# A change to a kernel

A Trainium2 kernel in raw Bass. Each change is traced through the code before it is run; then its result is given, and at the end why.

## The inputs

From the reference program:

~~~python
kernel_name = 'mk_seq_postln_d1_jaxref_r4_c45933'
_drawn_inputs = setup_inputs
def setup_inputs(seed: int=0):
    np.random.seed(seed)
    _w = jnp.asarray
    def _L0_attn_setup():
        import jax, jax.numpy as jnp
        import numpy as np
        K_FACTOR = 0.5
        key = jax.random.key(seed)
        k1, k2, k3, k4 = jax.random.split(key, 4)
        B, S, H, I = (1, 512, 1024, 2752)
        x = jax.random.normal(k1, (B, S, H), dtype=jnp.float32)
        w_gate = jax.random.normal(k2, (I, H), dtype=jnp.float32) * 0.02
        w_up = jax.random.normal(k3, (I, H), dtype=jnp.float32) * 0.02
        w_down = jax.random.normal(k4, (H, I), dtype=jnp.float32) * 0.02
        return {'x': x, 'w_gate': w_gate, 'w_up': w_up, 'w_down': w_down}
    _L0_attn_in = _L0_attn_setup()
    def _L0_ffn_setup():
        import jax, jax.numpy as jnp
        import numpy as np
        LORA_SCALING = 1.0 / 2.0
        def _qlora_linear(x, wq, A, B):
            w = jnp.tile(wq, (1, 4))
            base = x @ w.T
            lora = x @ A.T @ B.T
            return base + lora * LORA_SCALING
        key = jax.random.key(seed)
        ks = jax.random.split(key, 10)
        d, h, r = (1024, 2752, 2)
        return {'x': jax.random.normal(ks[0], (16, 1, d), dtype=jnp.float32), 'w1q': jax.random.normal(ks[1], (h, d // 4), dtype=jnp.float32) * 0.02, 'a1': jax.random.normal(ks[2], (r, d), dtype=jnp.float32) * 0.02, 'b1': jax.random.normal(ks[3], (h, r), dtype=jnp.float32) * 0.02, 'w3q': jax.random.normal(ks[4], (h, d // 4), dtype=jnp.float32) * 0.02, 'a3': jax.random.normal(ks[5], (r, d), dtype=jnp.float32) * 0.02, 'b3': jax.random.normal(ks[6], (h, r), dtype=jnp.float32) * 0.02, 'w2q': jax.random.normal(ks[7], (d, h // 4), dtype=jnp.float32) * 0.02, 'a2': jax.random.normal(ks[8], (r, h), dtype=jnp.float32) * 0.02, 'b2': jax.random.normal(ks[9], (d, r), dtype=jnp.float32) * 0.02}
    _L0_ffn_in = _L0_ffn_setup()
    _d = {'L0_attn_x': _L0_attn_in['x'], 'L0_attn_w_gate': _L0_attn_in['w_gate'], 'L0_attn_w_up': _L0_attn_in['w_up'], 'L0_attn_w_down': _L0_attn_in['w_down'], 'L0_ffn_w1q': _L0_ffn_in['w1q'], 'L0_ffn_a1': _L0_ffn_in['a1'], 'L0_ffn_b1': _L0_ffn_in['b1'], 'L0_ffn_w3q': _L0_ffn_in['w3q'], 'L0_ffn_a3': _L0_ffn_in['a3'], 'L0_ffn_b3': _L0_ffn_in['b3'], 'L0_ffn_w2q': _L0_ffn_in['w2q'], 'L0_ffn_a2': _L0_ffn_in['a2'], 'L0_ffn_b2': _L0_ffn_in['b2']}
    _x0 = _d['L0_attn_x']
    _d['L0_attn_x'] = jax.random.normal(jax.random.fold_in(jax.random.key(seed), 1), (2, 1024, 1024), dtype=_x0.dtype)
    del _x0
    return _d
def setup_inputs(seed=0):
    import zlib
    import numpy as np
    out = dict(_drawn_inputs(seed))
    spreads = {}
    factors = {'L0_ffn_a1': 8.0,
     'L0_ffn_b1': 8.0,
     'L0_ffn_a3': 8.0,
     'L0_ffn_b3': 8.0,
     'L0_ffn_a2': 8.0,
     'L0_ffn_b2': 8.0}
    for name, (base, spread) in spreads.items():
        noise = np.random.default_rng([zlib.crc32(name.encode()), seed]).standard_normal(out[name].shape)
        drawn = base * np.exp(spread * noise) if base else spread * noise
        out[name] = jnp.asarray(drawn.astype(out[name].dtype))
    for name, factor in factors.items():
        out[name] = (out[name] * factor).astype(out[name].dtype)
    return out
~~~

## The kernel

This version passes the check below. Parts that the changes do not touch are left out, as marked.

~~~python
from contextlib import ExitStack
import concourse.bass as bass
from concourse import mybir
F32 = mybir.dt.float32
F32R = mybir.dt.float32r
I8 = mybir.dt.int8
I32 = mybir.dt.int32
ALU = mybir.AluOpType
ACT = mybir.ActivationFunctionType
AX = mybir.AxisListType
P = 128
TOK, H, I = 2048, 1024, 2752
TB = 512
NB = TOK // TB
NT = TB // P
# ... lines 16 to 20 left out
assert sum(WIDTHS) == I
# ... lines 22 to 35 left out
YC = NC - Y_ROWS
J_Y = next(j for j in range(NJ) if SETS[j][-1] >= YC)
J_ORDER = list(range(J_Y, NJ)) + list(range(J_Y - 1, -1, -1))
# ... lines 39 to 46 stand in the diff
IQ = I // Q4
CQ = -(-IQ // P)
LASTQ = IQ - (CQ - 1) * P
PAIR = 2 * LASTQ
R = 2
LORA = 0.5
STEPS = (CQ - 1) * Q4 + Q4 // 2
IB = (CQ - 1) * Q4 * P + Q4 // 2 * PAIR
T2 = PAIR
LR = T2 + R
assert T2 % 32 == 0 and LR <= P
NW2 = 2 * CQ
UP = 32
QUAD = (0, UP, 2 * UP, 3 * UP)
LX = QUAD[-1] + 3 * R
PAIRS = STEPS // 2
# ... lines 63 to 71 stand in the diff
    twos = {2: (0, 1), 3: (2, 3)}
    ones = {2: (0,), 3: (1,), 4: (2,), 5: (3,)}
    return [(j, k, (twos if b == 0 or j == NJ - 1 else ones).get(k, ())) for j, k in at if 0 <= k < GROUPS + 2]
# ... lines 75 to 100 left out
class Steps:
# ... lines 102 to 115 left out
    def end(self, per, count):
        assert self.n == per, (self.n, per)
        base, n = self.outer.pop()
# ... lines 119 to 125 stand in the diff
            return ctx.enter_context(nc.semaphore(name))
        room = 212600
        arena = ctx.enter_context(nc.sbuf_tensor("arena", [P, room], I8))
        start = nc.sbuf_base - room if nc.sbuf_base >= room else 0
        at = {"next": start}
        def sb(name, shape, dt, size, offset=None):
            n = size
            for d in shape[1:]:
                n *= d
            o = at["next"] if offset is None else offset
            if offset is None:
                at["next"] = -(-(o + n) // 32) * 32
                assert at["next"] <= start + room, (name, at["next"] - start)
            at[name] = o
            return nc.alloc_sbuf_tensor_at(name, shape, dt, offset=o)
# ... lines 141 to 154 left out
        junkd = sb("junkd", [P, I], I8, 1)
        junka = sb("junka", [P, I // 2], I8, 1)
        ident = sb("ident", [P, P], F32, 4)
# ... lines 158 to 178 left out
        mv = sb("mv", [P, NT, 2], F32, 4)
        ve = sb("ve", [P, NT], F32, 4)
# ... lines 181 to 187 stand in the diff
        assert at["scr"] + 5 * H <= at["mags"]
        over = {"at": at["v"]}
        def put(name, shape, dt):
            n = 4
            for d in shape[1:]:
                n *= d
            o = over["at"]
            over["at"] = -(-(o + n) // 32) * 32
            return sb(name, shape, dt, 4, offset=o)
        w2h = put("w2h", [P, CQ, H], F32R)
        b13 = put("b13", [P, IB], F32R)
        a13s = put("a13s", [P, KH, LX], F32)
        a2raw = put("a2raw", [P, STEPS, R], F32)
        split_b = put("split_b", [P, 2], F32)
        split_x = put("split_x", [P, 2], F32)
        rep = put("rep", [P, 2, NT, P], F32)
        assert over["at"] <= at["hTh"]
        over["at"] = at["xTh"]
        w2l = put("w2l", [P, CQ, H], F32R)
        w2_in_place = sb("w2_in_place", [P, CQ, H], F32, 4, offset=at["w2l"])
        xa = put("xa", [P, 2, H], F32)
        assert over["at"] <= at["wh"]
        over["at"] = at["hTh"]
        xsh = put("xsh", [P, 2, KQ, TB], F32R)
        xsl = put("xsl", [P, 2, KQ, TB], F32R)
        lx = put("lx", [P, 2, TB], F32R)
        acc = put("acc", [P, 2, R, TB], F32)
        assert over["at"] <= at["y"]
        over["at"] = at["hTl"]
        hq0h = put("hq0h", [P, CQ, TB], F32R)
        hq0l = put("hq0l", [P, CQ, TB], F32R)
        hq1h = put("hq1h", [P, CQ, TB], F32R)
        w13l = put("w13l", [P, 2, 2, 512], F32R)
        assert over["at"] <= at["xTh"]
        over["at"] = at["wh"]
        hq1l = put("hq1l", [P, CQ, TB], F32R)
        w13h = put("w13h", [P, 2, 2, 512], F32R)
        assert over["at"] <= at["sgn"]
        hqh, hql = (hq0h, hq1h), (hq0l, hq1l)
        fold = (sb("fold0", [P, CQ, TB], F32, 4, offset=at["hq0l"]), sb("fold1", [P, CQ, TB], F32, 4, offset=at["hq1l"]))
        w13_in_place = sb("w13_in_place", [P, 2, 2, 512], F32, 4, offset=at["w13l"])
        ya = (sb("ya0", [P, 2, H], F32, 4, offset=at["w13l"]), sb("ya1", [P, 2, H], F32, 4, offset=at["w13h"]))
# ... lines 230 to 236 stand in the diff
        over["at"] = at["sgn"]
        braw = put("braw", [P, IB], F32)
        assert over["at"] <= at["ident"]
        over["at"] = at["scr"]
        rest = put("rest", [P, TB], F32)
        sel = put("sel", [P, R, LR], F32)
        assert over["at"] <= at["mags"]
        halves = sb("halves", [P, KH // 2, P], F32, 4, offset=at["rest"])
        def down_done(name, h):
            c = (at[name] - at[h]) // (TB * 4)
            assert c <= YC
# ... lines 248 to 250 left out
        psum = ctx.enter_context(nc.psum_tensor("banks", [P, 8, 512], F32))
        banks = [psum[:, i, :] for i in range(8)]
# ... lines 253 to 265 left out
        d_done, d_evac = sem("d_done"), sem("d_evac")
        probe, signs = sem("probe"), sem("signs")
        flag_ready = sem("flag_ready")
        x_in, ve_ready, rstd_ready, nb_ready, norm_done, x1_out = (
            sem("x_in"), sem("ve_ready"), sem("rstd_ready"), sem("nb_ready"), sem("norm_done"), sem("x1_out"))
        xa_in = [sem(f"xa_in{i}") for i in range(2)]
        small_in, b_zero, b_in, b_ready, sel_ready = (
            sem("small_in"), sem("b_zero"), sem("b_in"), sem("b_ready"), sem("sel_ready"))
        l_fold = sem("l_fold")
        w13_hi, w13_lo, w13_used = sem("w13_hi"), sem("w13_lo"), sem("w13_used")
        x1t_done, x1t_ready, t1_done, l_ready = sem("x1t_done"), sem("x1t_ready"), sem("t1_done"), sem("l_ready")
        gg_done, uu_done, s_done, h_done, f_done = (
            sem("gg_done"), sem("uu_done"), sem("s_done"), sem("h_done"), sem("f_done"))
        xs_ready = sem("xs_ready")
        a_in, tok_done, xf_out, xf_in = sem("a_in"), sem("tok_done"), sem("xf_out"), sem("xf_in")
        xt_in = [sem(f"xt_in{i}") for i in range(2)]
        rep_ready, xf_turned, xs0_hi, xs0_ready = sem("rep_ready"), sem("xf_turned"), sem("xs0_hi"), sem("xs0_ready")
# ... lines 283 to 286 left out
        passed_dve, passed_pool, passed_pe, passed_sp = (
            sem("passed_dve"), sem("passed_pool"), sem("passed_pe"), sem("passed_sp"))
# ... lines 289 to 309 left out
        def _(sp):
            def load(n, src, cols):
                if n >= RING:
                    sp.wait_ge(pe_used, n - RING + 1)
                sp.sem_inc(passed_sp, 1)
                sp.dma_start(w_in_place[:, ring(n, cols)], src).then_inc(raw_in[n % RING], 16)
            def load_gu(w, base, i):
                load(base + i, w[i, :, 0:width(i // KH)], width(i // KH))
            def load_x(b, k):
                if b:
                    sp.wait_ge(pe_used, gate_at(b) - KH + k + 1)
                sp.sem_inc(passed_sp, 1)
                sp.dma_start(x_in_place[:, k, :], xT[b, :, k * TB:(k + 1) * TB]).then_inc(x_raw[k], 16)
            def send_squares(b, n):
                for j, k, back in sent_at(b, n):
                    o, m = SETS[j][0] * TB, len(SETS[j]) * P
                    bounce = turning[b, j, :, 0:GROUPS * m]
                    if k == 0:
                        sp.wait_ge(squares_done, NT * (NJ * b + j + 1))
                        sp.sem_inc(passed_sp, 1)
                        sp.dma_start(bounce, squares[:, o:o + GROUPS * m]).then_inc(t_out, 16)
                    if back:
                        sp.wait_ge(t_out, 16 * (NJ * b + j + 1))
                        sp.sem_inc(passed_sp, 1)
# ... lines 334 to 337 left out
            def load_a_row(b, c):
                sp.wait_ge(squares_done, NT * NJ * b)
                sp.sem_inc(passed_sp, 1)
                sp.dma_start(v[:, c, I - H:I], arow[:, c, :]).then_inc(a_in, 16)
            def load_tokens(b, t):
                n = NT * b + t
                sp.wait_ge(x1_out, 16 * NT * (b + 1))
                if n >= 2:
                    sp.sem_inc(passed_sp, 1)
                    sp.wait_ge(xf_out, 16 * (n - 1))
                sp.sem_inc(passed_sp, 1)
                sp.dma_start(xt[n % 2][:, :], x1[b, :, t, :]).then_inc(xt_in[n % 2], 16)
            def store_folded(b, t):
                n = NT * b + t
# ... lines 352 to 369 stand in the diff
                        send_squares(b - 1, NG + i)
                    if b == 0 and i < KH // 2:
# ... lines 372 to 385 left out
            def x_tiles(b):
                sp.wait_ge(pe_used, down_at(b) + Y_USED)
                sp.sem_inc(passed_sp, 1)
# ... lines 389 to 406 left out
            def load_b(g, half):
                sp.wait_ge(b_zero, 1)
                for i, src in ((0, b1), (1, b3)):
                    r0 = UP * (2 * half + i) + R * g
# ... lines 411 to 428 stand in the diff
                    sp.wait_ge(w13_used, n - 1)
                else:
                    sp.wait_ge(pe_used, LAST_D + Y_USED)
                if h and p < 2:
                    sp.sem_inc(passed_sp, 1)
                    sp.wait_ge(out_done, 16 * NT * (2 * h - 1))
                for w in range(2):
                    sp.sem_inc(passed_sp, 1)
                    sp.dma_start(w13_in_place[:, n % 2, w, :], w13[p, w, :, :]).then_inc(w13_in[n % 2][w], 16)
            def load_y(b):
                if b % 2 == 0:
                    sp.wait_ge(w13_used, PAIRS * (b // 2 + 1))
                    sp.sem_inc(passed_sp, 1)
                    for i in range(2):
                        sp.dma_start(ya[i][:, :, :], x1[b, :, 2 * i:2 * i + 2, :]).then_inc(y_in[0], 16)
                else:
                    if b == 1:
                        sp.wait_ge(x1_out, 16 * NT * NB)
                    else:
                        sp.wait_ge(out_done, 16 * NT * (b - 1))
                    sp.sem_inc(passed_sp, 1)
                    sp.dma_start(y[:, :, :], x1[b, :, :, :]).then_inc(y_in[1], 16)
# ... lines 451 to 456 stand in the diff
                    load_w2((d - 5) // 2)
                if 12 <= d < 18:
# ... lines 459 to 466 stand in the diff
                load_13(0, p)
# ... lines 468 to 482 stand in the diff
        @block.gpsimd
        def _(pool):
            nc.gpsimd.memset(ident[:], 0.0).then_inc(pool_s, 1)
            pool.wait_ge(pool_s, 1)
            nc.gpsimd.affine_select(out=ident[:], in_=ident[:], compare_op=ALU.not_equal, fill=1.0, base=0,
# ... lines 488 to 492 left out
            def less(hi, lo, landed, done):
                nc.gpsimd.tensor_tensor(lo, landed, hi.bitcast(F32), ALU.subtract).then_inc(done, 1)
# ... lines 495 to 523 left out
            def inv_std(n, whole=slice(0, NT)):
                pool.wait_ge(ve_ready, n + 1)
                nc.gpsimd.tensor_tensor(rstd[:, whole], ve[:, whole], mhalf[:, whole], ALU.pow).then_inc(rstd_ready, 1)
# ... lines 527 to 532 left out
            for b in range(1, NB):
# ... lines 534 to 536 left out
                for i in range(NG):
                    low_gu(up_at(b), i)
                    if i == KH - 1:
                        inv_std(b - 1)
# ... lines 541 to 547 left out
            def low_13(h, p):
                n = PAIRS * h + p
# ... lines 550 to 552 left out
            def low_q(h, c, bb):
                rows = rows_of(c)
                pool.wait_ge(qh_done, FOLDS * h + 2 * c + bb + 1)
                nc.gpsimd.tensor_tensor(hql[bb][0:rows, c, :], fold[bb][0:rows, c, :], hqh[bb][0:rows, c, :].bitcast(F32),
                                        ALU.subtract).then_inc(ql_done, 1)
            def pairs(h):
# ... lines 559 to 566 stand in the diff
                        low_q(h, p // 2, 0)
# ... lines 568 to 573 stand in the diff
            pairs(1)
            inv_std(NB + 2)
            inv_std(2 * NB - 1, FRONT)
            inv_std(2 * NB, BACK)
        @block.scalar
        def _(act):
            st = Steps(act, act_s)
            def high(landed, count, hi, piece):
                act.wait_ge(landed, count)
                nc.scalar.copy(hi, piece).then_inc(hi_done, 1)
# ... lines 584 to 589 left out
            def high_x(b, k):
                act.wait_ge(x_raw[k], 16 * b + 16)
                nc.scalar.copy(xTh[:, k, :], x_in_place[:, k, :]).then_inc(x_hi, 1)
            def evac(b, j):
                if b >= 2 and j == J_A:
                    act.wait_ge(tok_done, NT * (b - 1))
                for t in range(NT):
# ... lines 597 to 603 left out
                    nc.scalar.activation(dst, banks[2 * t + j % 2][:, 0:width(j)], ACT.Silu).then_inc(g_freed, 1)
# ... lines 605 to 629 left out
            def turned(b, n):
                for j, g in cast_at(b, n):
                    if g == 0:
                        act.wait_ge(t_in[j % 2], 16 * GROUPS * (NJ // 2 * b + j // 2 + 1))
                    nc.scalar.copy(h_part(hTh, j, g), h_part(landed, j, g)).then_inc(t_hi, 1)
# ... lines 635 to 641 left out
            def norm(b):
                act.wait_ge(nb_ready, b + 1)
# ... lines 644 to 653 left out
            def norm_x1(b, t):
                norm_tile(t, y[:, t, :])
                send_tile(b, t, y[:, t, :], x1[b, :, t, :], x1_out)
            def norm_out(b, t):
                norm_tile(t, y_tile(b, t))
                send_tile(NB + b, t, y_tile(b, t), out[b, :, t, :], out_done)
            def copy_u(j):
                for t in range(NT):
# ... lines 662 to 665 left out
                    nc.scalar.copy(w0[:, in_chunk(j, t)], banks[2 * t + j % 2][:, 0:width(j)]).then_inc(u0_copied, 1)
# ... lines 667 to 707 left out
                down_then_up(b)
            for d in range(ND):
# ... lines 710 to 715 stand in the diff
                    e = d - (ND - NW2 - 2)
                    c, sl, rows = e // 2, slice((e % 2) * 512, (e % 2 + 1) * 512), rows2_of(e // 2)
                    act.wait_ge(w2_raw[e], 16)
                    nc.scalar.copy(w2h[0:rows, c, sl], w2_in_place[0:rows, c, sl]).then_inc(w2_hi, 1)
            def high_13(h, p):
                n = PAIRS * h + p
                for w in range(2):
                    act.wait_ge(w13_in[n % 2][w], 16 * (n // 2 + 1))
                    if n == 0 and w == 0:
                        act.wait_ge(pe_used, USED2)
# ... lines 726 to 732 stand in the diff
                    act.wait_ge(t1_done, i - 1)
                    act.wait_ge(l_fold, i - 1)
                for n in range(2):
                    nc.scalar.copy(x1T[:, i % 2, 4 * n:4 * n + 4, :].rearrange("p k t -> p (k t)"), banks[5 + n])\
                        .then_inc(x1t_ready, 1)
            def high_q(h, c, bb):
                rows = rows_of(c)
                act.wait_ge(f_done, FOLDS * h + 2 * c + bb + 1)
                nc.scalar.copy(hqh[bb][0:rows, c, :], fold[bb][0:rows, c, :]).then_inc(qh_done, 1)
            def pairs(h):
                for p in range(PAIRS):
                    if p < PAIRS - 1:
                        high_13(h, p + 1)
                    rows = rows_of(p // 2)
                    for bb in range(2):
                        s = number(h, p, bb)
                        if p == bb == 0:
# ... lines 750 to 756 stand in the diff
                        nc.scalar.activation(sg[0:rows, :, :], psum[0:rows, 4 * (s % 2):4 * (s % 2) + 2, :], ACT.Silu)\
                            .then_inc(s_done, 1)
                        if bb == 1 and ends(p):
# ... lines 760 to 778 stand in the diff
                        norm_out(b - 1, 2 * t)
                        norm_out(b - 1, 2 * t + 1)
# ... lines 781 to 783 left out
            for b in range(2):
                for k in range(KQ):
                    high_xf(b, k)
# ... lines 787 to 792 left out
            for n, tiles in ((2 * NB - 1, range(NT - 1)), (2 * NB, (NT - 1,))):
                act.wait_ge(nb_ready, n + 1)
                for t in tiles:
                    norm_out(NB - 1, t)
        @block.vector
        def _(dve):
# ... lines 799 to 822 left out
            def tokens(b, t):
                n = NT * b + t
                x = xt[n % 2]
                if t == 0:
                    dve.wait_ge(a_in, 16 * 2 * R * (b + 1))
                dve.wait_ge(xt_in[n % 2], 16 * (n // 2 + 1))
                for w in range(2):
                    for r in range(R):
                        st.done()
                        step(V.scalar_tensor_tensor(out=junkx[:, :], in0=x[:, :], scalar=1.0, in1=v[:, R * w + r, I - H:I],
                                                    op0=ALU.mult, op1=ALU.mult, accum_out=dots[:, b, t, w, r:r + 1]))
                st.done()
                step(V.tensor_tensor(x[:, 0:H // 2], x[:, 0:H // 2], x[:, H // 2:H], ALU.add))
                st.done()
                V.tensor_tensor(x[:, 0:HQ], x[:, 0:HQ], x[:, HQ:2 * HQ], ALU.add).then_inc(tok_done, 1)
# ... lines 838 to 971 left out
            def take_down(b1, n):
                dve.wait_ge(x_in, 16 * (b1 + 1))
                for t in range(NT):
# ... lines 975 to 979 left out
                    V.tensor_tensor(s, banks[2 * t + n][:, :], s, ALU.add).then_inc(d_evac, 1)
                dve.wait_ge(d_evac, 8 * b1 + 4 * (n + 1))
            def norm_sums(n, tile, tiles=range(NT), whole=slice(0, NT)):
                for t in tiles:
                    for i in range(2):
                        step(V.bn_stats(stats[:, t, i, :], tile(t)[:, i * 512:(i + 1) * 512]))
                    st.done_apart(passed_dve)
                    step(V.bn_aggr(mv[:, t, :], stats[:, t, :, :].rearrange("p n s -> p (n s)")))
                if tiles[-1] == whole.stop - 1:
                    st.done()
                    if n:
                        dve.wait_ge(norm_done, NT * min(n, 2 * NB - 1))
                        dve.sem_inc(passed_dve, 1)
                    V.tensor_scalar(ve[:, whole], mv[:, whole, 1], EPS, None, ALU.add).then_inc(ve_ready, 1)
            def norm_bias(n, whole=slice(0, NT)):
                dve.wait_ge(rstd_ready, n + 1)
                V.scalar_tensor_tensor(out=nbias[:, whole], in0=mv[:, whole, 0], scalar=-1.0, in1=rstd[:, whole], op0=ALU.mult,
                                       op1=ALU.mult).then_inc(nb_ready, 1)
# ... lines 998 to 1005 left out
            def take_up(b):
                masked(b, 0)
                for j in range(NJ):
                    for t in range(NT):
# ... lines 1010 to 1015 left out
                        V.tensor_tensor(s, banks[2 * t + j % 2][:, 0:width(j)], s, ALU.mult).then_inc(u_freed, 1)
# ... lines 1017 to 1023 left out
            def turn(b, j):
# ... lines 1025 to 1029 left out
                for t in range(NT):
                    dve.wait_ge(u_freed, 8 + 4 * NJ * b + 4 * j + t + 1)
                    src = w0[:, in_chunk(j, t)] if b == 0 else v[:, t, cols(j)]
# ... lines 1033 to 1043 left out
            def turned(b, j):
                for g in range(NT):
                    dve.wait_ge(t_hi, NT * (NJ * b + j) + g + 1)
                    V.tensor_tensor(h_part(hTl, j, g), h_part(landed, j, g), h_part(hTh, j, g).bitcast(F32),
                                    ALU.subtract).then_inc(t_lo, 1)
# ... lines 1049 to 1054 left out
            for k in range(KH):
                dve.wait_ge(x_hi, k + 1)
                V.tensor_tensor(xTl[:, k, :], x_in_place[:, k, :], xTh[:, k, :].bitcast(F32), ALU.subtract).then_inc(x_lo, 1)
# ... lines 1058 to 1073 left out
            for b in range(1, NB):
                if b > 1:
                    for j in range(NJ):
# ... lines 1077 to 1079 left out
                        if j < 2:
                            for t in (2 * j, 2 * j + 1):
                                tokens(b - 2, t)
                    dve.wait_ge(xf_out, 16 * NT * (b - 1))
                search(b)
                norm_sums(b - 1, lambda t: y[:, t, :])
                take_up(b)
            def fill(part, value):
                step(V.memset(part, value))
# ... lines 1089 to 1109 stand in the diff
            st.done()
# ... lines 1111 to 1124 stand in the diff
                if i:
                    dve.wait_ge(xs_ready, i)
                st.done()
                V.tensor_tensor(halves[:], x1T[:, i % 2, 0:KH // 2, :], x1T[:, i % 2, KH // 2:KH, :], ALU.add).then_inc(l_fold, 1)
                dve.wait_ge(l_fold, i + 1)
                step(V.tensor_tensor(xf[:], halves[:, 0:KQ, :], halves[:, KQ:2 * KQ, :], ALU.add))
                st.done()
                tt = slice(t * P, (t + 1) * P)
                step(V.tensor_copy(xsh[:, b % 2, :, tt], xf[:]))
# ... lines 1134 to 1143 stand in the diff
                step(V.tensor_scalar(rest[0:LX, :], bank[0:LX, :], split_x[0:LX, 0:1], None, ALU.mult))
                st.done()
                step(V.scalar_tensor_tensor(out=x, in0=x.bitcast(F32), scalar=split_x[0:LX, 1:2],
                                            in1=rest[0:LX, :], op0=ALU.mult, op1=ALU.add))
                st.done()
                dve.sem_inc(l_ready, 1)
            def pair(h, p, bb):
# ... lines 1151 to 1154 left out
                V.tensor_tensor(h2[0:rows, :, :], psum[0:rows, 4 * (s % 2) + 2:4 * (s % 2) + 4, :], sg[0:rows, :, :], ALU.mult)\
                    .then_inc(h_done, 1)
                dve.wait_ge(h_done, s + 1)
# ... lines 1158 to 1168 left out
                for i in range(2):
                    for r in range(R):
                        w, part = a2raw[0:rows, 2 * p + i, r:r + 1], acc[0:rows, bb, r, :]
# ... lines 1172 to 1182 left out
            def low_rank_h(b):
# ... lines 1184 to 1188 left out
                step(V.tensor_copy(hi, banks[4][T2:LR, :]))
                st.done()
                V.tensor_tensor(lo, banks[4][T2:LR, :], hi.bitcast(F32), ALU.subtract).then_inc(t2_ready, 1)
            def take_out(b, t):
                if t == 0:
                    dve.wait_ge(y_in[b % 2], (32, 16)[b % 2] * (b // 2 + 1))
                for n in range(2):
                    dve.wait_ge(e_done, 2 * NT * b + 2 * t + n + 1)
                    s = y_tile(b, t)[:, n * 512:(n + 1) * 512]
                    V.tensor_tensor(s, banks[2 * (t % 2) + n][:, :], s, ALU.add).then_inc(e_evac, 1)
            def pairs(h):
                for p in range(PAIRS):
                    for bb in range(2):
# ... lines 1202 to 1218 stand in the diff
                    if last and t == NT - 2:
                        norm_bias(n, FRONT)
                norm_bias(NB + b + last, BACK if last else slice(0, NT))
            for b in range(2):
                for k in range(KQ):
# ... lines 1224 to 1230 stand in the diff
                second(2 * h + 1)
        @block.tensor
        def _(pe):
# ... lines 1234 to 1238 left out
            def chunk(b, base, j, done, first_waits, takes_x=False):
                for i in range(KH):
# ... lines 1241 to 1245 left out
                    for t in range(NT):
# ... lines 1247 to 1249 left out
                        ins = three(banks[2 * t + j % 2][:, 0:width(j)], xTh[:, i, tt], xTl[:, i, tt], wh[:, w],
# ... lines 1251 to 1254 left out
            def silu_taken(b, n):
                pe.wait_ge(g_freed, 4 * NJ * (b + 1) + n)
                pe.sem_inc(passed_pe, 1)
            def copied(n):
                pe.wait_ge(u0_copied, n)
            def taken_up(b, n):
                pe.wait_ge(u_freed, 8 + 4 * NJ * b + n)
                pe.sem_inc(passed_pe, 1)
# ... lines 1263 to 1281 left out
            def up(b):
                def waits(j, t):
                    if j < 2:
                        pe.wait_ge(d_evac, 8 * (b - 1) + 4 * j + t + 1)
                        pe.sem_inc(passed_pe, 1)
# ... lines 1287 to 1289 left out
            def down(b, bank_waits):
                for d in range(ND):
# ... lines 1292 to 1294 left out
                    if n == 0 and j is not None:
                        pe.wait_ge(t_lo, NT * (NJ * b + j + 1))
                        pe.sem_inc(passed_pe, 1)
                    w = ring(down_at(b) + d)
                    for t in range(NT):
# ... lines 1300 to 1302 left out
                        dst, first, last = banks[2 * t + n][:, :], d < 2, d >= ND - 2
# ... lines 1304 to 1311 left out
            for i in range(24):
                nc.tensor.transpose(banks[7][:, 0:P], ident[:, :], ident[:, :])
# ... lines 1314 to 1320 left out
                down(b - 1, lambda t, n: silu_taken(b, 4 * n + t + 1))
                up(b)
# ... lines 1323 to 1354 stand in the diff
                                           start=k == 0, stop=k == KH - 1)
                ins.then_inc(t1_done, 1)
            def pair(h, p, bb):
                s, c, rows, n = number(h, p, bb), p // 2, rows_of(p // 2), PAIRS * h + p
                if p == 0 and h == 0:
                    pe.wait_ge(xs0_ready, KQ * (bb + 1))
                    if bb == 0:
                        pe.wait_ge(d_evac, 8 * NB)
                    else:
# ... lines 1364 to 1375 stand in the diff
                xh, xl = xsh[:, bb, :, :], xsl[:, bb, :, :]
                for w in range(2):
                    if bb == 0:
                        pe.wait_ge(w13_lo, 2 * n + w + 1)
                        pe.sem_inc(passed_pe, 1)
                    if p:
                        pe.wait_ge((s_done, h_done)[w], s - 1)
                        pe.sem_inc(passed_pe, 1)
                    for i in range(2):
                        if h and p == bb == 0:
                            pe.wait_ge(e_evac, 4 * NT - 3 + 2 * w + i)
                            pe.sem_inc(passed_pe, 1)
                        if h and p == 0 and bb == w == i == 1:
                            pe.wait_ge(l_ready, 4)
                            pe.sem_inc(passed_pe, 1)
                        if h == p == bb == i == 0 and w == 1:
                            pe.wait_ge(xs0_ready, 2 * KQ)
                            pe.sem_inc(passed_pe, 1)
                        dst = banks[4 * (s % 2) + 2 * w + i][0:rows, :]
# ... lines 1395 to 1400 left out
                if h == p == bb == 0:
                    pe.wait_ge(l_ready, 1)
                    pe.sem_inc(passed_pe, 1)
                for i in range(2):
                    mm = slice((2 * p + i) * P, (2 * p + i) * P + rows) if p < PAIRS - 1 else \
                        slice(2 * p * P + i * rows, 2 * p * P + (i + 1) * rows)
                    for w, done in enumerate((gg_done, uu_done)):
                        p0 = QUAD[2 * i + w]
                        nc.tensor.matmul(banks[4 * (s % 2) + 2 * w + i][0:rows, :], b13[p0:p0 + 3 * R, mm],
                                         lx[p0:p0 + 3 * R, bb, :], start=False, stop=True).then_inc(done, 1)
            def low_rank_h(b):
                pe.wait_ge(acc_ready, b + 1)
                pe.sem_inc(passed_pe, 1)
                if b % 2 == 0:
                    pe.wait_ge(s_done, number(b // 2, PAIRS - 1, 1) + 1)
                else:
                    pe.wait_ge(t2_ready, b)
                pe.sem_inc(passed_pe, 1)
                for r in range(R):
                    ins = nc.tensor.matmul(banks[4][0:LR, :], sel[:, r, :], acc[:, b % 2, r, :], start=r == 0, stop=r == R - 1)
                ins.then_inc(t2_done, 1)
            def down_2(b):
                h, bb = b // 2, b % 2
                def bank_waits(t):
                    if bb == 0 and t < 2:
                        pe.wait_ge(h_done, number(h, PAIRS - 1, 0) + 1)
                    else:
                        pe.wait_ge(e_evac, 2 * (NT * b + t - 1))
                    pe.sem_inc(passed_pe, 1)
                def product(t, n, c):
                    rows, w, tt = rows2_of(c), slice(n * 512, (n + 1) * 512), slice(t * P, (t + 1) * P)
                    ins = three(banks[2 * (t % 2) + n][:, :], hqh[bb][0:rows, c, tt], hql[bb][0:rows, c, tt], w2h[0:rows, c, w],
                                w2l[0:rows, c, w], c == 0, c == CQ - 1)
                    if c == CQ - 1:
                        ins.then_inc(e_done, 1)
                def all_but_last(t, n):
# ... lines 1437 to 1447 stand in the diff
                all_but_last(0, 0)
                all_but_last(0, 1)
# ... lines 1450 to 1455 left out
                pe.sem_inc(passed_pe, 1)
# ... lines 1457 to 1464 left out
                for t in range(2, NT):
# ... lines 1466 to 1468 left out
                    turn_next(t)
                    all_but_last(t, 1)
# ... lines 1471 to 1477 stand in the diff
            pe.wait_ge(w2_lo, NW2)
            for h in range(2):
                for p in range(PAIRS):
# ... lines 1481 to 1526 left out
    for at in (0, LASTQ):
# ... lines 1528 to 1546 left out
~~~

## The check

Each version is built for the chip and then run in the instruction-level simulator with its race detector on. The run must end, and the outputs must be finite and agree with the reference within bounds. A version can fail by a data race, a semaphore race, a deadlock, NaN or inf, wrong values, a read of memory that it has not written, or a refusal by the build. The simulator fills memory that was never written with NaN and refuses most reads of bytes that still belong to an earlier tile.

## Change 1, to the kernel above

~~~diff
--- before.py
+++ after.py
@@ -39,8 +39,8 @@
 D_ORDER = [c for j in J_ORDER for c in SETS[j][::-1]]
 Y_USED = 2 * (NC - SETS[J_Y][0])
 assert TAIL == P // 2 and sorted(D_ORDER) == list(range(NC))
-XF_BANKS = ((4, 6, 5), (2, 3, 7))
-FOLDED = [(0, 0), (0, 1), (1, 0), (1, 1), (0, 2), (1, 2)]
+XF_BANKS = ((4, 6, 5), (2, 3, 7), (5, 6, 7))
+FOLDED = [(0, 0), (0, 1), (1, 0), (1, 1), (0, 2), (1, 2), (2, 0), (2, 1), (2, 2)]
 Q4 = 4
 HQ = H // Q4
 KQ = HQ // P
@@ -63,9 +63,9 @@
 FOLDS = 2 * CQ
 SENT_0 = (16, 20, 24, 32, 36, 43)
 CAST_0 = (21, 25, 29, 37, 41, 47)
-A_AT = (8, 11, 12, 13)
-TOKENS_AT = (14, 15, 21, 24)
-STORE_AT = (19, 22, 30, 31)
+A_AT, A_LAST = (8, 11, 12, 13), (6, 8, 10, 12)
+TOKENS_AT, TOKENS_LAST = (14, 15, 21, 24), (13, 14, 20, 23)
+STORE_AT, STORE_LAST = (19, 22, 30, 31), (18, 21, 27, 28)
 def sent_at(b, n):
     first = SENT_0 if b == 0 else [KH * (j + 2) - 1 for j in range(NJ)]
     at = [(j, n - f) for j, f in enumerate(first)]
@@ -119,7 +119,7 @@
         self.base, self.n = base, n + per * count
 def program(nc, xT, xtok, wg, wu, wd, w13, w2, a13, arow, a2, b1, b3, out):
     x1 = nc.dram_tensor("x1", (NB, P, NT, H), F32, kind="Internal").ap()
-    folded = nc.dram_tensor("folded", (2, P, NT * HQ), F32, kind="Internal").ap()
+    folded = nc.dram_tensor("folded", (3, P, NT * HQ), F32, kind="Internal").ap()
     turning = nc.dram_tensor("turning", (NB, NJ, P, NT * CW), F32, kind="Internal").ap()
     with ExitStack() as ctx:
         def sem(name):
@@ -181,7 +181,7 @@
         mhalf = sb("mhalf", [P, NT], F32, 4)
         rstd = sb("rstd", [P, NT], F32, 4)
         nbias = sb("nbias", [P, NT], F32, 4)
-        dots = sb("dots", [P, 2, NT, 2, R], F32, 4)
+        dots = sb("dots", [P, NB - 1, NT, 2, R], F32, 4)
         xt = (sb("xt0", [P, H], F32, 4, offset=at["scr"]), sb("xt1", [P, H], F32, 4, offset=at["junkd"]))
         assert at["junkd"] + 4 * H <= at["ident"]
         junkx = sb("junkx", [P, H], I8, 1, offset=at["scr"] + 4 * H)
@@ -230,7 +230,8 @@
         over["at"] = at["sgn"]
         x1T = put("x1T", [P, 2, KH, P], F32)
         xf = put("xf", [P, KQ, P], F32)
-        assert over["at"] <= at["junkd"]
+        rep2 = put("rep2", [P, NT, P], F32)
+        assert over["at"] <= at["ident"]
         over["at"] = at["sgn"]
         sg = put("sg", [P, 2, TB], F32)
         h2 = put("h2", [P, 2, TB], F32)
@@ -352,18 +353,18 @@
                 sp.wait_ge(tok_done, n + 1)
                 sp.sem_inc(passed_sp, 1)
                 sp.dma_start(folded[b, :, t * HQ:(t + 1) * HQ], xt[n % 2][:, 0:HQ]).then_inc(xf_out, 16)
-            def tokens_at(b, i):
-                if i in A_AT:
-                    load_a_row(b, A_AT.index(i))
-                if i in STORE_AT:
-                    store_folded(b - 2, STORE_AT.index(i))
-                if i in TOKENS_AT:
-                    load_tokens(b - 2, TOKENS_AT.index(i))
+            def tokens_at(b, i, a_at, store_at, load_at):
+                if i in a_at:
+                    load_a_row(b, a_at.index(i))
+                if i in store_at:
+                    store_folded(b - 2, store_at.index(i))
+                if i in load_at:
+                    load_tokens(b - 2, load_at.index(i))
             def load_gate(b):
                 for i in range(NG):
                     load_gu(wg, gate_at(b), i)
                     if b >= 2:
-                        tokens_at(b, i)
+                        tokens_at(b, i, A_AT, STORE_AT, TOKENS_AT)
                     if b == 1:
                         send_squares(0, i)
                     if b >= 2:
@@ -411,18 +412,20 @@
                     sp.dma_start(braw[r0:r0 + R, :], src).then_inc(b_in, 16)
             def load_xa(b, t):
                 sp.wait_ge(x1_out, 16 * NT * (b + 1))
-                i = NT * (b - 2) + t
                 sp.sem_inc(passed_sp, 1)
-                if i < 2:
-                    sp.wait_ge(xf_turned, 6)
+                if t < 2:
+                    sp.wait_ge(xf_turned, (6, 9)[t])
                 else:
-                    sp.wait_ge(x1t_done, i - 1)
+                    sp.wait_ge(x1t_done, t - 1)
                 sp.sem_inc(passed_sp, 1)
-                sp.dma_start(xa[:, i % 2, :], x1[b, :, t, :]).then_inc(xa_in[i % 2], 16)
+                sp.dma_start(xa[:, (t + 1) % 2, :], x1[b, :, t, :]).then_inc(xa_in[t % 2], 16)
             def load_xf(b):
                 sp.wait_ge(xf_out, 16 * NT * (b + 1))
                 sp.sem_inc(passed_sp, 1)
-                sp.dma_start(xa[:, b, :], folded[b, :, :]).then_inc(xf_in, 16)
+                if b == 2:
+                    sp.wait_ge(xf_turned, 2)
+                    sp.sem_inc(passed_sp, 1)
+                sp.dma_start(xa[:, b % 2, :], folded[b, :, :]).then_inc(xf_in, 16)
             def load_13(h, p):
                 n = PAIRS * h + p
                 if n >= 2:
@@ -451,6 +454,7 @@
             for d in range(ND):
                 load_d(NB - 1, d)
                 send_squares(NB - 1, NG + d)
+                tokens_at(NB, d, A_LAST, STORE_LAST, TOKENS_LAST)
                 if d == 5:
                     sp.wait_ge(pe_used, LAST_D)
                 if 5 <= d < 5 + 2 * NW2 and d % 2:
@@ -459,8 +463,8 @@
                     load_b((d - 12) // 2, d % 2)
                 if d == 18:
                     load_small()
-                if d in (20, 22):
-                    load_xf((d - 20) // 2)
+                if d in (33, 35):
+                    load_xf((d - 33) // 2)
                 if d == 26:
                     x_tiles(NB - 1)
             for p in range(2):
@@ -468,15 +472,16 @@
             for h in range(2):
                 for p in range(2, PAIRS):
                     load_13(h, p)
-                    if p == PAIRS - 2:
-                        load_y(2 * h + 1)
-                if h == 0:
-                    load_xa(2, 0)
-                    load_xa(2, 1)
+                    if h == 0 and p == PAIRS - 2:
+                        load_xf(2)
+                    if h and p == PAIRS - 2:
+                        load_y(3)
                 load_y(2 * h)
                 if h == 0:
-                    for i in range(2, 2 * NT):
-                        load_xa(2 + i // NT, i % NT)
+                    load_xa(3, 0)
+                    load_y(1)
+                    for t in range(1, NT):
+                        load_xa(3, t)
                     for p in range(2):
                         load_13(1, p)
             sp.wait_ge(out_done, 16 * NT * NB)
@@ -559,8 +564,6 @@
                 for p in range(PAIRS):
                     if p < PAIRS - 1:
                         low_13(h, p + 1)
-                    if h == p == 0:
-                        inv_std(NB - 1)
                     if p and ends(p - 1):
                         low_q(h, (p - 1) // 2, 1)
                     if ends(p):
@@ -568,6 +571,7 @@
                 low_q(h, CQ - 1, 1)
             low_13(0, 0)
             pairs(0)
+            inv_std(NB - 1)
             inv_std(NB)
             low_13(1, 0)
             inv_std(NB + 1)
@@ -710,6 +714,7 @@
                 high_d(NB - 1, d)
                 turned(NB - 1, NG + d)
                 if d == 29:
+                    act.wait_ge(tok_done, 3 * NT)
                     act.wait_ge(b_in, 16 * 12)
                     nc.scalar.mul(b13[0:LX, :], braw[0:LX, :], LORA).then_inc(b_ready, 1)
                 if d >= ND - NW2 - 2 and d < ND - 2:
@@ -726,7 +731,7 @@
                     nc.scalar.copy(w13h[:, n % 2, w, :], w13_in_place[:, n % 2, w, :]).then_inc(w13_hi, 1)
             def high_xf(b, k):
                 act.wait_ge(xf_turned, FOLDED.index((b, k)) + 1)
-                nc.scalar.copy(xsh[:, b, k, :], banks[XF_BANKS[b][k]]).then_inc(xs0_hi, 1)
+                nc.scalar.copy(xsh[:, b % 2, k, :], banks[XF_BANKS[b][k]]).then_inc(xs0_hi, 1)
             def turned_x(i):
                 act.wait_ge(x1t_done, i + 1)
                 if i >= 2:
@@ -750,7 +755,7 @@
                             if h == 0:
                                 act.wait_ge(b_ready, 2)
                             else:
-                                act.wait_ge(l_fold, 2 * NT)
+                                act.wait_ge(l_fold, NT)
                         act.wait_ge(gg_done, 2 * (s + 1))
                         if s:
                             act.wait_ge(h_done, s)
@@ -760,19 +765,21 @@
                             high_q(h, p // 2, 0)
                         if bb == 0 and p and ends(p - 1):
                             high_q(h, (p - 1) // 2, 1)
-                        if p in (4, 5):
+                        if h and p in (4, 5):
                             if p == 4 and bb == 0:
-                                act.wait_ge(nb_ready, (NB, NB + 2)[h])
-                            t = 2 * (p - 4) + bb
-                            if h == 0:
-                                norm_x1(NB - 1, t)
-                            else:
-                                norm_out(1, t)
+                                act.wait_ge(nb_ready, NB + 2)
+                            norm_out(1, 2 * (p - 4) + bb)
                 high_q(h, CQ - 1, 1)
             def second(b):
+                if b == 0:
+                    for k in range(KQ):
+                        high_xf(2, k)
+                    act.wait_ge(nb_ready, NB)
+                    for t in range(NT):
+                        norm_x1(NB - 1, t)
                 for t in range(NT):
-                    if b + 2 < NB:
-                        turned_x(NT * b + t)
+                    if b == 1:
+                        turned_x(t)
                     if b % 2 and t < 2:
                         if t == 0:
                             act.wait_ge(nb_ready, NB + b)
@@ -1089,21 +1096,26 @@
                 st.done()
             V.memset(braw[:, :], 0.0).then_inc(b_zero, 1)
             turned(NB - 1, NJ - 1)
+            for t in range(NT):
+                tokens(NB - 2, t)
             for part, new, old, n in ((split_b, (LORA, -1.0), (0.0, 1.0), 2 * R), (split_x, (1.0, -1.0), (0.0, 1.0), R)):
                 for i in range(2):
                     fill(part[:, i:i + 1], old[i])
                     for p0 in QUAD:
                         fill(part[p0:p0 + n + R, i:i + 1], new[i])
                         fill(part[p0:p0 + n, i:i + 1], old[i])
+            dve.wait_ge(xf_out, 16 * NT * (NB - 1))
             fill(sel[:, :, :], 0.0)
             for r in range(R):
                 V.memset(sel[:, r, T2 + r:T2 + r + 1], LORA).then_inc(sel_ready, 1)
+            def replicate(to, b):
+                for i in range(2):
+                    for g in range(3):
+                        part = to[:, :, 2 * UP * i:2 * UP * (i + 1)].rearrange("p t (w c) -> p t w c", w=2)
+                        V.tensor_copy(part[:, :, :, R * g:R * (g + 1)], dots[:, b, :, :, :]).then_inc(rep_ready, 1)
             fill(rep[:, :, :, :], 0.0)
             for b in range(2):
-                for i in range(2):
-                    for g in range(3):
-                        part = rep[:, b, :, 2 * UP * i:2 * UP * (i + 1)].rearrange("p t (w c) -> p t w c", w=2)
-                        V.tensor_copy(part[:, :, :, R * g:R * (g + 1)], dots[:, b, :, :, :]).then_inc(rep_ready, 1)
+                replicate(rep[:, b, :, :], b)
             dve.wait_ge(small_in, 16 * 2)
             dve.wait_ge(b_ready, 1)
             step(V.tensor_scalar(braw[0:LX, :], braw[0:LX, :], split_b[0:LX, 0:1], None, ALU.mult))
@@ -1111,14 +1123,16 @@
             V.scalar_tensor_tensor(out=b13[0:LX, :], in0=b13[0:LX, :].bitcast(F32), scalar=split_b[0:LX, 1:2],
                                    in1=braw[0:LX, :], op0=ALU.mult, op1=ALU.add).then_inc(b_ready, 1)
             dve.wait_ge(b_ready, 2)
+            fill(rep2[:, :, :], 0.0)
+            replicate(rep2[:, :, :], 2)
             for n in range(2):
                 take_down(NB - 1, n)
             def low_xf(b, k):
                 dve.wait_ge(xs0_hi, 2 * b + k + 1)
-                V.tensor_tensor(xsl[:, b, k, :], banks[XF_BANKS[b][k]], xsh[:, b, k, :].bitcast(F32), ALU.subtract)\
+                V.tensor_tensor(xsl[:, b % 2, k, :], banks[XF_BANKS[b][k]], xsh[:, b % 2, k, :].bitcast(F32), ALU.subtract)\
                     .then_inc(xs0_ready, 1)
             def fold_x(b, t):
-                i = NT * (b - 2) + t
+                i = t
                 dve.wait_ge(x1t_ready, 2 * (i + 1))
                 if t == 0:
                     dve.wait_ge(uu_done, 4 * PAIRS)
@@ -1134,10 +1148,10 @@
                 st.done()
                 V.tensor_tensor(xsl[:, b % 2, :, tt], xf[:], xsh[:, b % 2, :, tt].bitcast(F32), ALU.subtract).then_inc(xs_ready, 1)
             def low_rank_x(b):
-                if b < 2:
+                if b < NB - 1:
                     dve.wait_ge(xf_turned, FOLDED.index((b, 2)) + 1)
                 else:
-                    dve.wait_ge(t1_done, NT * (b - 1))
+                    dve.wait_ge(t1_done, NT)
                 bank, x = banks[(5, 7, 7, 7)[b]], lx[0:LX, b % 2, :]
                 st.done()
                 step(V.tensor_copy(x, bank[0:LX, :]))
@@ -1202,17 +1216,21 @@
                         pair(h, p, bb)
                         if p == PAIRS - 1:
                             sums_done()
-                        if h == p == 0 and bb == 1:
-                            norm_bias(NB - 1)
             def second(b):
                 low_rank_h(b)
                 last = b == NB - 1
+                if b == 0:
+                    for k in range(KQ):
+                        low_xf(2, k)
+                    low_rank_x(2)
+                    norm_sums(NB - 1, lambda t: y[:, t, :])
+                    norm_bias(NB - 1)
                 for t in range(NT):
-                    if b + 2 < NB:
-                        fold_x(b + 2, t)
+                    if b == 1:
+                        fold_x(3, t)
                     take_out(b, t)
-                    if b + 2 < NB and t == NT - 1:
-                        low_rank_x(b + 2)
+                    if b == 1 and t == NT - 1:
+                        low_rank_x(3)
                     dve.wait_ge(e_evac, 2 * NT * b + 2 * (t + 1))
                     n = NB + b + (last and t == NT - 1)
                     norm_sums(n, lambda t: y_tile(b, t), [t], slice(0, NT) if not last else FRONT if t < NT - 1 else BACK)
@@ -1224,7 +1242,6 @@
                     low_xf(b, k)
             for b in range(2):
                 low_rank_x(b)
-            norm_sums(NB - 1, lambda t: y[:, t, :])
             for h in range(2):
                 pairs(h)
                 second(2 * h)
@@ -1323,32 +1340,38 @@
             down(NB - 1, lambda t, n: taken_up(NB - 1, 4 * (NJ - 2 + n) + t + 1))
             def turn_folded(b, k):
                 bank = XF_BANKS[b][k]
-                pe.wait_ge(d_evac, 8 * (NB - 1) + 4 * (bank % 2) + bank // 2 + 1)
+                if b < 2:
+                    pe.wait_ge(d_evac, 8 * (NB - 1) + 4 * (bank % 2) + bank // 2 + 1)
+                else:
+                    pe.wait_ge(h_done, 2 * PAIRS)
                 pe.sem_inc(passed_pe, 1)
                 if k < KQ:
                     pe.wait_ge(xf_in, 16 * (b + 1))
                 else:
-                    pe.wait_ge(rep_ready, 12)
+                    pe.wait_ge(rep_ready, 6 * (b + 1) if b == 2 else 12)
                 for t in range(NT):
-                    src = xa[:, b, t * HQ + k * P:t * HQ + (k + 1) * P] if k < KQ else rep[:, b, t, :]
+                    if k < KQ:
+                        src = xa[:, b % 2, t * HQ + k * P:t * HQ + (k + 1) * P]
+                    else:
+                        src = rep[:, b, t, :] if b < 2 else rep2[:, t, :]
                     ins = nc.tensor.transpose(banks[bank][:, t * P:(t + 1) * P], src, ident[:, :])
                 ins.then_inc(xf_turned, 1)
             def turn_x(i):
                 pe.wait_ge(xa_in[i % 2], 16 * (i // 2 + 1))
                 if i == 0:
-                    pe.wait_ge(h_done, 2 * PAIRS)
+                    pe.wait_ge(xs0_ready, 3 * KQ)
                 else:
                     pe.wait_ge(x1t_ready, 2 * i)
                 for k in range(KH):
                     ins = nc.tensor.transpose(banks[5 + k // 4][:, (k % 4) * P:(k % 4 + 1) * P],
-                                              xa[:, i % 2, k * P:(k + 1) * P], ident[:, :])
+                                              xa[:, (i + 1) % 2, k * P:(k + 1) * P], ident[:, :])
                 ins.then_inc(x1t_done, 1)
             def low_rank(i):
-                b, t = 2 + i // NT, i % NT
+                t = i
                 pe.wait_ge(x1t_ready, 2 * (i + 1))
                 pe.sem_inc(passed_pe, 1)
                 if t == 0:
-                    pe.wait_ge(l_ready, b)
+                    pe.wait_ge(l_ready, 3)
                     pe.sem_inc(passed_pe, 1)
                 for k in range(KH):
                     ins = nc.tensor.matmul(banks[7][0:LX, t * P:(t + 1) * P], a13s[:, k, :], x1T[:, i % 2, k, :],
@@ -1364,12 +1387,13 @@
                         pe.wait_ge(l_ready, 2)
                     pe.sem_inc(passed_pe, 1)
                 elif p == 0:
-                    pe.wait_ge(xs_ready, NT * (bb + 1))
+                    if bb == 0:
+                        pe.wait_ge(xs0_ready, 3 * KQ)
+                        pe.wait_ge(l_ready, 3)
+                    else:
+                        pe.wait_ge(xs_ready, NT)
                     pe.sem_inc(passed_pe, 1)
-                    if bb == 0:
-                        pe.wait_ge(l_ready, 3)
-                        pe.sem_inc(passed_pe, 1)
-                    pe.wait_ge(x1t_ready, 4 * NT)
+                    pe.wait_ge(x1t_ready, 2 * NT)
                     if bb:
                         pe.wait_ge(t2_ready, 2)
                     pe.sem_inc(passed_pe, 1)
@@ -1437,11 +1461,14 @@
                     for c in range(CQ - 1):
                         product(t, n, c)
                 def turn_next(t):
-                    if b + 2 < NB:
-                        turn_x(NT * b + t)
+                    if b == 0 and t == 0:
+                        for k in range(KQ + 1):
+                            turn_folded(2, k)
+                    if b == 1:
+                        turn_x(t)
                 def low_rank_next(t):
-                    if b + 2 < NB:
-                        low_rank(NT * b + t)
+                    if b == 1:
+                        low_rank(t)
                 bank_waits(0)
                 pe.wait_ge(ql_done, FOLDS * h + 2 * (CQ - 1) + bb)
                 pe.sem_inc(passed_pe, 1)
@@ -1471,7 +1498,7 @@
                     product(t, 1, CQ - 1)
                     low_rank_next(t)
             pe.wait_ge(small_in, 16 * 2)
-            for b, k in FOLDED:
+            for b, k in FOLDED[:6]:
                 turn_folded(b, k)
             pe.wait_ge(b_ready, 2)
             pe.wait_ge(sel_ready, R)
~~~

### Trace

1. Hunks in order.
- `XF_BANKS` gains (5,6,7). `FOLDED` gains (2,0), (2,1), (2,2).
- `A_LAST`, `TOKENS_LAST` and `STORE_LAST` are new. DRAM `folded` becomes 3 deep, `dots` NB-1 = 3 deep. `rep2` is placed after `xf`, bounded by `ident`.
- SP: `tokens_at` takes schedules and also runs in the last down. `load_xf(0/1)` moves to d = 33/35 and `load_xf(2)` is added at p = 9. `load_xa` serves b = 3 only. `load_y(1)` moves.
- Pool: `inv_std(NB-1)` moves after `pairs(0)`.
- ACT: a `tok_done` wait at d = 29. `norm_x1(3)` and `high_xf(2,k)` go to `second(0)`. The `l_fold` wait becomes NT.
- DVE: `tokens(2,t)`, an `xf_out` wait, `replicate`, and `rep2`. `norm_sums(3)`, `norm_bias(3)`, `low_xf(2)` and `low_rank_x(2)` go to `second(0)`. Only b = 3 uses `fold_x`.
- PE: `turn_folded(2,·)` in `down_2(0)`, `turn_x`/`low_rank` for b = 1 only, and changed pair waits.

2. Constants. IQ = 688, CQ = 6, LASTQ = 48, PAIR = 96, STEPS = 22, PAIRS = 11, IB = 2752, LX = 102, HQ = 256, KQ = 2. Hence 3*KQ = 6, and `xs0_ready` gets two increments for each of b = 0, 1, 2, so 6 is reachable. `low_xf(2,k)` waits `xs0_hi` 5 and 6, which are the fifth and sixth copies. `high_xf(2,k)` waits `xf_turned` 7 and 8, and `low_rank_x(2)` waits 9. All agree with `FOLDED`.

3. Does `rep2` land on live bytes? From `sgn`: `x1T` is 0..8192, `xf` 8192..9216, `rep2` 9216..11264. `sg` and `h2` take 0..8192, so pairs(0) do not touch it. `braw` takes 0..11008 and does overlap. Its last read makes `b13`, with `.then_inc(b_ready, 1)`, and `dve.wait_ge(b_ready, 2)` precedes `fill(rep2...)`. If `rep2` reaches `junkd` it meets `xt1`, whose last store is covered by `dve.wait_ge(xf_out, 16 * NT * (NB - 1))`. Those bytes are free.

4. Could `xt1` hit `braw`? DVE clears `braw` before `tokens(2,·)`, and SP writes it at d = 12..17 while `xt1` loads at d = 14 and 23. They overlap only if `sgn` reserves under 11008 bytes before `junkd`. The old assert shows at least 9216. The declaration of `sgn` is left out, so this remains a reservation.

5. The a rows in `v`. Row c occupies v bytes 11008c+6912 to 11008c+11008: 6912..11008, 17920..22016, 28928..33024, 39936..44032. The overlays are `w2h` 0..24576, `b13` 24576..35584, `a13s` 35584..38848, `a2raw` to 39024, the splits 39040..39104, `rep` 39104..43200. ACT writes `b13` after `act.wait_ge(tok_done, 3 * NT)` at d = 29, and `w2h` starts at e = 0, d = ND-14, which with ND = 44 (assumed 2*NC) is d = 30. The small load at d = 18 misses every row. `rep` is filled by DVE after its own token reads. The row loads wait `squares_done` 16*NJ, so `v` has been read. `a_in` is waited at 16*4*3 = 192, which is 12 row loads. The overlap is ordered.

6. Token schedule by number. Loads n = 8, 9 at d = 13, 14 wait `xf_out` 112 and 128, both from earlier stores. Load n = 10 at d = 20 waits 144, with store 8 issued at 18. Load n = 11 at d = 23 waits 160, with store 9 issued at 21. Stores 10 and 11 are at 27 and 28. Each wait names increments already issued on SP. Loads into a slot follow the store of its previous tile.

7. Can this loop stop? ACT blocks at d = 29 for `tok_done` 12, and the last token load is at SP d = 23, whose ring wait needs PE work from lower d. DVE reaches the tokens after `turned(NB - 1, NJ - 1)`. The return loads for j = 5 come at n = 55+2, 55+3, that is d = 9 and 10, before SP's first `tok_done` wait at d = 18. The last ACT cast position lies in left-out `cast_at`; it must be below 18 or so. The row load at d = 6 waits all squares one place before the j = 5 send at d = 7. The j = 4 returns are at d = 1..4, so DVE's turning is not starved. No printed cycle.

8. `sel` and `rest` lie on `xt0`, and the `xf_out` wait precedes `fill(sel...)`. `rest` is first written later still.

9. `xa` slots. `load_xf(2)` writes slot 0 after `xf_turned` 2, so both data transposes of b = 0 are finished, and it arrives after w13 waits that place PE beyond (1,·), so its `xf_in` increments cannot meet the b = 1 wait. `load_xa(3,0)` writes slot 1 after 6. t = 1 writes slot 0 after 9. t = 2 and 3 wait `x1t_done` 1 and 2. PE reads `(i + 1) % 2` with `xa_in[i % 2]` at 16, 16, 32, 32. The two parities match.

10. PSUM for fold 2. The last pair of h = 0 is s = 21, banks 4..7. PE waits `h_done` 22, which follows the Silu read of 4 and 5 and the DVE read of 6 and 7. Turns go to 5, 6, 7; bank 4 stays for `low_rank_h`, 0..3 for the output. `turn_x(0)` reuses 5 and 6 after `xs0_ready` 6, and `low_rank(0)` reuses 7 after `l_ready` 3. Next, pair s = 22 uses 0..3 behind `e_evac` 13..16, and s = 23 uses 4..7 behind `t2_ready` 2, `x1t_ready` 8 and `l_ready` 4. No two engines meet in a bank.

11. `xsh[:,0]` and `lx[:,0]` are overwritten in `second(0)`. ACT waits `xf_turned` 7, which PE reaches only after `h_done` 22, so all pairs are complete. The Trainium skill's TensorE page also states that matmuls complete in program order. `xsh[:,1]` waits `uu_done` 44 = 22 pairs times 2. `x1T` slots over `sg` and `h2` are next rewritten in pairs(1) after `l_fold` 4 and `gg_done`, which PE emits after its `low_rank` reads.

12. Moved norm 3. DVE `norm_sums(3)` waits `norm_done` 12, signals ve 4; Pool, free after `pairs(0)`, gives `rstd_ready` 4; DVE `norm_bias(3)`; ACT waits nb 4 and writes x1. The next norm waits `norm_done` 16 before `ve` changes. `y` stays intact through pairs(0), since `load_y(1)` waits `x1_out` 256. `load_xa(3,0)` waits the same 256, which ACT reaches before any `turned_x`. `load_13(1,0)` sits behind `x1t_done` 2, reached by PE in `down_2(1)`. The chain runs forward.

13. `rep_ready`: 6 per batch, waited at 12 for (0,2) and (1,2) and 18 for (2,2). `dots` grows by 64 bytes; the total cannot be formed from printed lines.

14. Weighing. Counts, slots and banks close. What remains is unseen: the size of `sgn`, the arena slack and `cast_at`. The riskiest new access is ACT's write of `b13` over the a row in `v`, closed by `act.wait_ge(tok_done, 3 * NT)`. The forecast is that the version will pass.

Verdict before the run: it passes the check (chance of passing: 85 in 100).

### Result

The version passed the check.

## Why change 1 passed

A near version failed with a semaphore race:

~~~text
SemaphoreRace: SP (I-2308) waits for semaphore $182 xf_out >= 144, which can be met by SP (I-2288) (incremented it to 144) and also by SP (I-2301) (incremented it to 160): on hardware the wait may pass after either.
~~~

From that version to this one:

~~~diff
--- before.py
+++ after.py
@@ -65,6 +65,6 @@
 CAST_0 = (21, 25, 29, 37, 41, 47)
 A_AT, A_LAST = (8, 11, 12, 13), (6, 8, 10, 12)
-TOKENS_AT, TOKENS_LAST = (14, 15, 21, 24), (13, 14, 21, 23)
-STORE_AT, STORE_LAST = (19, 22, 30, 31), (18, 20, 27, 28)
+TOKENS_AT, TOKENS_LAST = (14, 15, 21, 24), (13, 14, 20, 23)
+STORE_AT, STORE_LAST = (19, 22, 30, 31), (18, 21, 27, 28)
 def sent_at(b, n):
     first = SENT_0 if b == 0 else [KH * (j + 2) - 1 for j in range(NJ)]
~~~

The change's weakest place is the set of `xf_out` counts in the last down. `load_tokens` for tile n waits for `16 * (n - 1)`, and every `store_folded` adds 16 to that one semaphore. SP runs `STORE_LAST` before `TOKENS_LAST` within one d.

In the near version, store 8 is at d = 18 (to 144), store 9 at d = 20 (to 160), and load 10 at d = 21 waits for 144. Both stores are in flight. The message names this: `xf_out >= 144` can be met by I-2288 or by I-2301. That 144 might then not mean that `xt[0]` has been stored.

Here load 10 is at d = 20 and store 9 at d = 21. SP passes the 144 wait before it issues store 9, so only stores up to 8 can supply the count. Load 11 at d = 23 waits for 160, and store 10 comes at d = 27.

Loads 8 and 9 wait for 112 and 128, after stores 6 and 7. `dve.wait_ge(xf_out, 16 * NT * (b - 1))` at b = 3 already demands 128, before the norm whose `x1_out` count `load_tokens` awaits.

The rule comes from the message. The Trainium skill's DMA page agrees: two DMAs in flight that share a semaphore can fill each other's count.

On a chip. No chip run of this version is shown, and a pass in the simulator leaves that open.

The trace in hindsight. The forecast was right. Step 6 decided the token schedule and its numbers recount correctly, but its test, "Each wait names increments already issued on SP", also holds in the near version. It never asked whether a later store was already in flight, so it did not exclude the failure shown. Step 9 checked `xf_in` only against `load_xf(2)`; the count of 16 with `load_xf(0)` and `load_xf(1)` at d = 33 and 35 was not tested, and the printed lines do not show what satisfies the detector there. Steps 4, 5, 7 and 13 rested partly on left-out lines: `sgn`, the assumed ND, `cast_at` and the arena total. The pass settles these doubts for the simulator's run.

To carry over. When DMA stores and waits on one shared semaphore are rescheduled, check for each wait that no later DMA which also increments it can be in flight, unless its increment is ordered after those that the wait counts, as well as that the needed increment has been issued.
